# A change to a kernel

A Trainium2 kernel in raw Bass. Each change is traced through the code before it is run; then its result is given, and at the end why.

## The inputs

From the reference program:

~~~python
kernel_name = 'mk_gnn_resnorm_d4_gnn_r16_982e66'
~~~

The reference program's inputs, by name, type and shape:

~~~text
x: float32 [3125, 128]
src: int32 [103125]
dst: int32 [103125]
edge_type_3: int32 [103125]
L0_gnn_W: float32 [3, 128, 128]
L0_gnn_a_src: float32 [3, 128]
L0_gnn_a_dst: float32 [3, 128]
L0_gnn_b: float32 [3, 128]
L1_gnn_g_in: float32 [128]
L1_gnn_be_in: float32 [128]
L1_gnn_w1: float32 [128, 256]
L1_gnn_b1: float32 [256]
L1_gnn_g1: float32 [256]
L1_gnn_be1: float32 [256]
L1_gnn_w2: float32 [256, 128]
L1_gnn_b2: float32 [128]
L1_gnn_g2: float32 [128]
L1_gnn_be2: float32 [128]
L2_gnn_W: float32 [3, 128, 128]
L2_gnn_att_src: float32 [3, 4, 32]
L2_gnn_att_dst: float32 [3, 4, 32]
L2_gnn_bias: float32 [3, 128]
L2_gnn_rel_w: float32 [3]
L3_gnn_wq: float32 [128, 128]
L3_gnn_bq: float32 [128]
L3_gnn_wk: float32 [128, 128]
L3_gnn_bk: float32 [128]
L3_gnn_wv: float32 [128, 128]
L3_gnn_bv: float32 [128]
L3_gnn_wo: float32 [128, 128]
L3_gnn_bo: float32 [128]
L3_gnn_w1: float32 [128, 512]
L3_gnn_b1: float32 [512]
L3_gnn_w2: float32 [512, 128]
L3_gnn_b2: float32 [128]
L3_gnn_g1: float32 [128]
L3_gnn_be1: float32 [128]
L3_gnn_g2: float32 [128]
L3_gnn_be2: float32 [128]
~~~

## The kernel

This version passes the check below. Parts that the changes do not touch are left out, as marked.

~~~python
from contextlib import ExitStack
import concourse.bass as bass
from concourse import mybir
F32 = mybir.dt.float32
F16 = mybir.dt.float16
BF16 = mybir.dt.bfloat16
I32 = mybir.dt.int32
U32 = mybir.dt.uint32
ALU = mybir.AluOpType
ACT = mybir.ActivationFunctionType
AX = mybir.AxisListType
N = 3125
P = 125
NB = N // P
D = 128
PAD = 128
ROWS = 128
E = 103125
CH = P
NCH = E // CH
R = 3
DG = 5
NG = N // DG
GW = R * NB * DG
GE = GW + 1
SUB = 25
NSUB = E // SUB
ROW = CH // SUB
WIN = 2
STAGES = 3
# ... lines 31 to 47 left out
def prepare(nc, K, S):
    HEAD = 112
    CUT = 63
    SPLIT = (slice(0, HEAD), slice(HEAD, P))
    with ExitStack() as ctx:
        sb = lambda name, shape, dt: ctx.enter_context(nc.sbuf_tensor(name, shape, dt))
        ei = sb("ei", [P, 3, NCH], I32)
        ef = K.zT[0:P, 0:3 * NCH].rearrange("p (k c) -> p k c", k=3)
        q = sb("q", [P, NCH], F32)
        q5 = sb("q5", [P, NCH], F32)
        top = sb("subtop", [P, NCH // SUB], F32)
        shared_room = sb("above", [P, 10313], F32)
        above = shared_room[:].bitcast(F16)[:, 0:NCH // SUB * NG].rearrange("p (c g) -> p c g", c=NCH // SUB)
        ones = sb("ones16", [P, P], F16)
        picked = sb("picked", [P, P, DG], F32)
        gi = sb("gi", [P, DG], I32)
        gf = sb("gf", [P, DG], F32)
        gb = sb("gb", [P, DG], F32)
        wlo = sb("wlo", [P, DG], F32)
        need = sb("need", [P, DG], F32)
# ... lines 68 to 74 stand in the diff
        ki = sb("ki", [P, GE], I32)
        pi = sb("pi", [P, PAD, 2], I32)
        wt = sb("wt", [D, 6, D], F32)
# ... lines 78 to 88 stand in the diff
                for h in SPLIT:
                    sp.dma_start(ei[h, 1], K.dst_in.rearrange("(p c) -> p c", p=P)[h]).then_inc(dst_loaded, 16)
                for k, edges in ((0, K.src_in), (2, K.typ_in)):
                    for h in SPLIT:
                        sp.dma_start(ei[h, k], edges.rearrange("(p c) -> p c", p=P)[h]).then_inc(src_loaded, 16)
                sp.dma_start(K.cols[:], K.cols_in).then_inc(consts, 16)
                sp.dma_start(K.wext[:, :, 0:D], K.w_in.rearrange("k f j -> f k j")).then_inc(consts, 16)
                sp.dma_start(K.rows[:], K.rows_in.partition_broadcast(128)).then_inc(consts, 16)
                for h in SPLIT:
                    sp.dma_start(K.x[h], K.x_in.rearrange("(b p) f -> p b f", p=P)[h]).then_inc(consts, 16)
                sp.wait_ge(keys_ready, 2)
                for h in SPLIT:
                    sp.dma_start(K.edge_keys[:].rearrange("(p c) -> p c", p=P)[h],
                                 K.keys[h].rearrange("p c k -> p (c k)")).then_inc(keys_out, 16)
                sp.wait_ge(keys_out, 32)
                for dst, src in ((K.w1[:], K.w1_in.rearrange("f (j o) -> f j o", j=2)),
                                 (K.w2[:], K.w2_in.rearrange("(j f) o -> f j o", j=2)),
                                 (K.wqkv[:, 0:D], K.wq_in), (K.wqkv[:, D:2 * D], K.wk_in), (K.wqkv[:, 2 * D:3 * D], K.wv_in),
                                 (K.wo[:], K.wo_in), (K.fw1[:], K.fw1_in.rearrange("f (j o) -> f j o", j=4)),
                                 (K.fw2[:], K.fw2_in.rearrange("(j f) o -> f j o", j=4))):
                    sp.dma_start(dst, src).then_inc(weights, 16)
                sp.wait_ge(consts, 80)
                sp.wait_ge(weights, 128)
            @block.gpsimd
            def _(pool):
                pool.iota(si[:], [[1, P], [P, DG]], channel_multiplier=0).then_inc(iotas, 1)
                pool.memset(K.ident[:], 0.0).then_inc(cleared, 1)
                pool.memset(K.ident16[:], 0.0).then_inc(cleared, 1)
                pool.memset(K.zeros[:], 0.0).then_inc(made, 1)
                pool.wait_ge(cleared, 2)
                for mat in (K.ident, K.ident16):
                    pool.affine_select(out=mat[:], in_=mat[:], compare_op=ALU.not_equal, fill=1.0, base=0,
                                       pattern=[[-1, 128]], channel_multiplier=1).then_inc(made, 1)
                pool.iota(gi[:], [[P, DG]], channel_multiplier=1).then_inc(iotas, 1)
# ... lines 123 to 134 stand in the diff
            def _(v):
                link = Chain(v, own)
                fs, fd, ft = ef[:, 0], ef[:, 1], ef[:, 2]
                link(v.memset(ones[:], 1.0))
                v.wait_ge(iotas, 1)
                link(v.tensor_copy(order[:], si[:]))
                v.wait_ge(dst_loaded, 32)
                link(v.tensor_copy(fd, ei[:, 1]))
                link(v.tensor_scalar(q5[:], fd, -2.0, 1.0 / DG, ALU.add, ALU.mult))
                link(v.tensor_scalar(q5[:], q5[:], ROUND, None, ALU.add))
                link(v.tensor_scalar(q5[:], q5[:], -ROUND, None, ALU.add))
                v.wait_ge(src_loaded, 64)
                v.tensor_copy(ft, ei[:, 2]).then_inc(own, 1)
                link.n += 1
                link(v.tensor_copy(fs, ei[:, 0]))
# ... lines 150 to 152 left out
                v.scalar_tensor_tensor(K.keys[:, :, 0], q[:], -float(P), fs, ALU.mult, ALU.add).then_inc(keys_ready, 1)
                link(v.scalar_tensor_tensor(fd, q5[:], float(GW - DG), fd, ALU.mult, ALU.add))
                link(v.scalar_tensor_tensor(fd, ft, float(NB * DG), fd, ALU.mult, ALU.add))
                v.scalar_tensor_tensor(K.keys[:, :, 1], q[:], float(DG), fd, ALU.mult, ALU.add).then_inc(keys_ready, 1)
                link(v.tensor_reduce(top[:], q5[:].rearrange("p (c e) -> p c e", e=SUB), AX.X, ALU.max))
                for c in range(NCH // SUB):
                    v.tensor_scalar(above[:, c], order[:], top[:, c:c + 1], None, ALU.is_gt).then_inc(compared, 1)
                v.wait_ge(iotas, 5)
                link(v.tensor_copy(gf[:], gi[:]))
                link(v.tensor_scalar(gb[:], gf[:], float(GW), None, ALU.mult))
                v.tensor_copy(K.group_base[:], ti[:])
                v.tensor_copy(K.iota_col[:], ki[:])
                v.tensor_copy(K.iota_pair[:], pi[:])
                v.wait_ge(made, 3)
                v.wait_ge(counted, 2)
                for n, (c0, c1) in enumerate(((0, CUT), (CUT, P))):
                    v.tensor_tensor(picked[:, c0:c1], K.ps[0:P, 5 + n, 0:(c1 - c0) * DG].rearrange("p (c j) -> p c j", j=DG),
                                    K.ident[0:P, c0:c1].unsqueeze(2).to_broadcast([P, c1 - c0, DG]),
                                    ALU.mult).then_inc(own, 1)
                link.n += 2
                v.wait_ge(own, link.n)
                link(v.tensor_reduce(wlo[:], picked[:].rearrange("p c j -> p j c"), AX.X, ALU.add))
# ... lines 175 to 228 stand in the diff
                    for n, (c0, c1) in enumerate(((0, CUT), (CUT, P))):
                        ins = pe.matmul(K.ps[0:P, 5 + n, 0:(c1 - c0) * DG], ones[:], above[:, c, c0 * DG:c1 * DG],
# ... lines 231 to 247 stand in the diff
                            pe.transpose(K.ps[0:P, j, n * P:(n + 1) * P], win[:, j, w, :, k],
                                         K.ident[0:P, 0:P]).then_inc(turned, 1)
@phase
def count_edges(nc, K, S):
    OHS = 5
    SLOTS = 25
    STEPS = NCH // SLOTS
    HALVES = ((0, 13), (13, NB))
    ADDED = (3, 8, 13, 18, 23)
    with ExitStack() as ctx:
        sb = lambda name, shape, dt: ctx.enter_context(nc.sbuf_tensor(name, shape, dt))
        lo1 = sb("lo1", [P, P // DG, PAD, WIN], BF16)
        col1 = sb("col1", [P, SLOTS, GE], BF16)
        stage, total = K.stage, K.total
        lo_wide = lo1[:].rearrange("p s l w -> p (s l w)")[:, 0:SLOTS * PAD].rearrange("p (s l) -> p s l", l=PAD)
        (hot, counted, taken, summed, diag, wide_hot, wide_used, moved, turned) = (
            S("count_" + n) for n in ("hot", "counted", "taken", "summed", "diag",
                                      "wide_hot", "wide_used", "moved", "turned"))
        stored = K.stored
        def columns_of(eng, bank):
            eng.wait_ge(turned, min(4 * bank + 4, NB))
            w = min(4 * P, N - 4 * P * bank)
            return K.zT[:, 4 * P * bank:4 * P * bank + w], K.ps[:, bank, 0:w]
        with nc.Block() as block:
            @block.gpsimd
            def _(pool):
                with pool.Fori(0, NB) as i:
                    pool.wait_ge(moved, 5 * i + 7)
                    for own in [stage[0:P, bass.ds(i % STAGES, 1), r, bass.ds(i, 1), 0:P] for r in range(R)] + \
                            [total[0:P, bass.ds(i % 2, 1), bass.ds(i, 1), 0:P]]:
                        own = own.rearrange("p a h d -> p (a h) d")
                        pool.tensor_tensor(own, own, K.ident16[0:P, 0:P].unsqueeze(1), ALU.add).then_inc(diag, 1)
            @block.vector
            def _(v):
                wide = v.value_load(K.wide[0:1, 0:1], min_val=0, max_val=1)
                with v.If(wide < 1):
                    with v.Fori(0, NB) as i:
                        for b in range(P // DG):
                            v.wait_ge(counted, i * (P // DG) + b + 1)
                            if b % OHS == 0:
                                v.tensor_tensor(
                                    lo1[:, b:b + OHS], K.iota_pair[:].unsqueeze(1).to_broadcast([P, OHS, PAD, WIN]),
                                    K.window_lo[:, bass.ds(i * (P // DG) + b, OHS)].unsqueeze(2)
                                    .to_broadcast([P, OHS, PAD, WIN]), ALU.is_equal)
                            for w in range(WIN):
                                ins = v.tensor_scalar(
                                    col1[:, b % OHS * WIN + w], K.iota_col[:],
                                    K.window_col[:, bass.ds(i * (P // DG) + b, 1), w], None, ALU.is_equal)
# ... lines 296 to 312 left out
            def _(pe):
                pe.sem_inc(counted, OHS)
                pe.sem_inc(moved, 1)
                def add_up(i, n, own=True):
                    slot, q = (i % STAGES, n - 1) if own else ((i + STAGES - 1) % STAGES, 4)
                    pe.wait_ge(taken, i * (P // DG) + 5 * n + OHS)
                    pe.wait_ge(moved, 5 * i + n + 1)
                    for half, (h0, h1) in enumerate(HALVES):
                        for r in range(R):
                            ins = pe.matmul(K.ps[0:P, OHS + half, 0:(h1 - h0) * NB], K.ident16[0:P, 0:P],
                                            stage[0:P, bass.ds(slot, 1), r, h0:h1, bass.ds(25 * q, 25)]
                                            .rearrange("p a h d -> p (a h) d"), start=(r == 0), stop=(r == R - 1))
                    ins.then_inc(summed, 1)
                wide = pe.value_load(K.wide[0:1, 0:1], min_val=0, max_val=1)
                with pe.If(wide < 1):
                    with pe.Fori(0, NB) as i:
                        for b in range(P // DG):
                            s = b % OHS
                            pe.wait_ge(hot, i * (P // DG) + b + 1)
                            pe.wait_ge(taken, i * (P // DG) + b + 1)
                            for w in range(WIN):
                                ins = pe.matmul(K.ps[0:P, s, 0:GW], lo1[:, b, 0:P, w], col1[:, s * WIN + w, 0:GW],
                                                start=(w == 0), stop=(w == WIN - 1))
                            ins.then_inc(counted, 1)
                            if b in ADDED:
                                add_up(i, ADDED.index(b), own=(b != ADDED[0]))
                with pe.Else():
                    pe.sem_inc(wide_used, 1)
                    def five_groups(i):
                        for s in range(OHS):
                            pe.wait_ge(taken, i * OHS + s + 1)
                            pe.matmul(K.ps[:, s, :], K.zeros[0:P, 0:128], K.zeros[0:P], start=True, stop=True)
                            with pe.Fori(0, STEPS) as c:
                                pe.wait_ge(wide_hot, i * (OHS * STEPS) + s * STEPS + c + 1)
                                for w in range(SLOTS):
                                    ins = pe.matmul(K.ps[0:P, s, 0:GW], lo_wide[:, w, 0:P], col1[:, w, 0:GW],
                                                    start=False, stop=False, skip_group_check=True)
                                ins.then_inc(wide_used, 1)
                            pe.matmul(K.ps[:, s, 0:128], K.zeros[0:P, 0:128], K.zeros[0:P, 0:128], start=False, stop=False,
                                      skip_group_check=True).then_inc(counted, 1)
# ... lines 353 to 359 left out
                for n in range(NB):
                    if n == 4 * OHS:
                        pe.wait_ge(moved, 5 * NB + 2)
                    pe.transpose(K.ps[:, n // 4, (n % 4) * P:(n % 4 + 1) * P], K.x[:, n], K.ident[0:P, 0:P]
                                 ).then_inc(turned, 1)
            @block.scalar
            def _(act):
                act.sem_inc(taken, OHS)
                def move_total(i, n):
# ... lines 369 to 372 left out
                    for half, (h0, h1) in enumerate(HALVES):
                        ins = act.activation(total[0:P, bass.ds(slot, 1), h0:h1, 25 * q:25 * q + 25]
                                             .rearrange("p a h d -> p (a h) d"),
                                             K.ps[0:P, OHS + half, 0:(h1 - h0) * NB].rearrange("p (h d) -> p h d", d=NB),
                                             ACT.Copy)
                    ins.then_inc(moved, 1)
                with act.Fori(0, NB) as i:
                    act.wait_ge(stored, 64 * i + 64)
                    for b in range(P // DG):
                        act.wait_ge(counted, i * (P // DG) + b + 1 + OHS)
                        dst = stage[0:P, bass.ds(i % STAGES, 1), :, :, DG * b:DG * (b + 1)]
                        act.activation(dst.rearrange("p a r h d -> p (a r h) d"),
                                       K.ps[0:P, b % OHS, 0:GW].rearrange("p (x d) -> p x d", d=DG),
                                       ACT.Copy).then_inc(taken, 1)
# ... lines 387 to 389 left out
                for bank in range(1, 7, 2):
                    act.activation(*columns_of(act, bank), ACT.Copy)
            @block.sync
            def _(sp):
                sp.sem_inc(stored, 64 * STAGES)
                with sp.Fori(0, NB) as i:
                    sp.wait_ge(diag, 4 * i + 4)
                    sp.wait_ge(stored, 64 * i + 64 * STAGES)
                    for r in range(R):
                        sp.dma_start(K.counts[r, :, bass.ds(i, 1)].rearrange("p a h d -> p (a h d)"),
                                     stage[:, bass.ds(i % STAGES, 1), r].rearrange("p a h d -> p (a h d)")).then_inc(stored, 16)
                    sp.dma_start(K.counts_all[:, bass.ds(i, 1)].rearrange("p a h d -> p (a h d)"),
                                 total[:, bass.ds(i % 2, 1)].rearrange("p a h d -> p (a h d)")).then_inc(stored, 16)
@phase
def turn_to_columns(nc, K, S, tag, src, dst):
    turned = S(tag + "_turned")
    with nc.Block() as block:
        @block.tensor
        def _(pe):
            for k in range(NB):
                pe.transpose(K.ps[:, k // 4, (k % 4) * P:(k % 4 + 1) * P], src[0:P, k, 0:D],
                             K.ident[0:P, 0:P]).then_inc(turned, 1)
        def move(eng, bank):
            eng.wait_ge(turned, min(4 * bank + 4, NB))
            w = min(4 * P, N - 4 * P * bank)
            out, got = dst[:, 4 * P * bank:4 * P * bank + w], K.ps[:, bank, 0:w]
            return out, got
        @block.vector
        def _(v):
            for bank in range(0, 7, 2):
                out, got = move(v, bank)
                v.tensor_copy(out, got)
        @block.scalar
        def _(act):
            for bank in range(1, 7, 2):
                out, got = move(act, bank)
                act.activation(out, got, ACT.Copy)
@phase
def batch_norm(nc, K, S, tag, z, out, g=None, b=None, relu=False, rows=None, bias=None):
    with ExitStack() as ctx:
        sb = lambda name, shape, dt: ctx.enter_context(nc.sbuf_tensor(tag + name, shape, dt))
# ... lines 431 to 433 left out
        own, rstd, turned, filled_v, filled_a = (S(tag + "_" + n) for n in
                                                 ("own", "rstd", "turned", "filledv", "filleda"))
        with nc.Block() as block:
            def bank(eng, m):
                eng.wait_ge(turned, min(4 * m + 4, NB))
                w = min(500, N - 500 * m)
                return z[:, 500 * m:500 * m + w], K.ps[:, m, 0:w]
            if rows is not None:
                @block.tensor
                def _(pe):
                    for k in range(NB):
                        pe.transpose(K.ps[:, k // 4, (k % 4) * P:(k % 4 + 1) * P], rows[0:P, k, 0:D],
                                     K.ident[0:P, 0:P]).then_inc(turned, 1)
            @block.vector
            def _(v):
                link = Chain(v, own)
                for m in range(7):
                    if rows is not None and m % 2 == 0:
                        dst, got = bank(v, m)
                        v.tensor_scalar(dst, got, 1.0 if bias is None else bias, None,
                                        ALU.mult if bias is None else ALU.add).then_inc(filled_v, 1)
                        v.wait_ge(filled_v, m // 2 + 1)
                    elif rows is not None:
# ... lines 457 to 473 left out
            def _(act):
                if rows is not None:
                    for m in range(1, 7, 2):
                        dst, got = bank(act, m)
                        act.activation(dst, got, ACT.Identity, bias=0.0 if bias is None else bias).then_inc(filled_a, 1)
# ... lines 479 to 484 left out
def rows_norm(nc, K, S, tag, x, cols=None, dst=None, store=None):
    PIECES = ((0, 12), (12, 20), (20, NB))
    by_act = lambda k: k < 16 or k == 24
    with ExitStack() as ctx:
        sb = lambda name, shape, dt: ctx.enter_context(nc.sbuf_tensor(tag + name, shape, dt))
# ... lines 490 to 492 left out
        summed, added, own, known, rstd, scaled, by_a, by_v, turned, stored = (S(tag + "_" + n) for n in (
            "summed", "added", "own", "known", "rstd", "scaled", "bya", "byv", "turned", "stored"))
        done_a = lambda k: sum(by_act(i) for i in range(k))
        moved_by_act = lambda m: m % 2 == 1
        with nc.Block() as block:
            @block.tensor
            def _(pe):
                if cols is not None:
                    for k in range(NB):
                        out = K.ps[0:P, k // 4, k % 4 * D:(k % 4 + 1) * D]
                        pe.transpose(out, cols[:, k * P:(k + 1) * P], K.ident[:]).then_inc(summed, 1)
                if dst is not None:
                    for k0, k1 in PIECES:
                        pe.wait_ge(by_a, done_a(k1))
                        pe.wait_ge(by_v, k1 - done_a(k1))
                        for k in range(k0, k1):
                            pe.transpose(K.ps[:, k // 4, k % 4 * P:(k % 4 + 1) * P], x[:, k], K.ident[0:P, 0:P]
                                         ).then_inc(turned, 1)
            def column_move(m):
                w = min(4 * P, N - 4 * P * m)
                return dst[:, 4 * P * m:4 * P * m + w], K.ps[:, m, 0:w]
            @block.vector
            def _(v):
# ... lines 516 to 521 left out
                def statistics(p):
                    k0, k1 = PIECES[p]
                    for k in range(k0, k1):
                        if cols is not None and k % 4 == 0:
# ... lines 526 to 534 left out
                def scale(p):
# ... lines 536 to 540 left out
                    for k in range(k0, k1):
                        if not by_act(k):
                            v.tensor_scalar(x[:, k], x[:, k], mv[:, k, 0:1], mv[:, k, 1:2], ALU.subtract,
# ... lines 544 to 551 left out
                if dst is not None:
                    for m in range(7):
                        if not moved_by_act(m):
                            v.wait_ge(turned, min(4 * m + 4, NB))
                            v.tensor_copy(*column_move(m))
            @block.scalar
            def _(act):
# ... lines 559 to 566 left out
                if dst is not None:
                    for m in range(7):
                        if moved_by_act(m):
                            act.wait_ge(turned, min(4 * m + 4, NB))
                            act.activation(*column_move(m), ACT.Copy)
            if store is not None:
                @block.sync
                def _(sp):
                    rows = store.rearrange("(b p) f -> p b f", p=P)
                    for k0, k1 in PIECES:
                        sp.wait_ge(by_a, done_a(k1))
                        sp.wait_ge(by_v, k1 - done_a(k1))
                        for h in (slice(0, 112), slice(112, P)):
                            sp.dma_start(rows[h, k0:k1], x[h, k0:k1]).then_inc(stored, 16)
                    sp.wait_ge(stored, 32 * len(PIECES))
class Scores:
    def __init__(self, sb, S, H, F, hx, rooms, like=None):
# ... lines 584 to 606 left out
    def project(self, pe, K, k, bank=lambda b: b % 7, banks=7, room=lambda b: None):
# ... lines 608 to 613 left out
    def move_and_exp(self, act, K, bank=lambda b: b % 7):
        for b in range(NB):
            act.wait_ge(self.proj, b + 1)
            act.activation(self.hx[:, b, 0:self.W], K.ps[0:P, bank(b), 0:self.W], ACT.Copy).then_inc(self.projv, 1)
# ... lines 618 to 623 left out
    def high(self, act, q):
        s = slice(5 * q, 5 * q + 5)
        act.wait_ge(self.vals_ready, 4 * q + 4)
        act.activation(self.parts[:, s, :, 0], self.val[:, q % self.rooms].rearrange("p b h a f -> p b h (a f)"),
                       ACT.Copy).then_inc(self.part, 1)
    def factors(self, v, link):
# ... lines 630 to 636 left out
        v.tensor_reduce(gmax[:, 0, 0:H], a_s.rearrange("p b h -> p h b"), AX.X, ALU.max).then_inc(self.mx, 1)
        v.tensor_reduce(gmax[:, 0, H:H + 1], self.piece[:], AX.X, ALU.max).then_inc(self.mx, 1)
# ... lines 639 to 642 left out
        v.tensor_tensor(self.asg[:], a_s, G, ALU.subtract).then_inc(self.asr, 1)
# ... lines 644 to 669 left out
    def low(self, v, q):
        s = slice(5 * q, 5 * q + 5)
        v.wait_ge(self.part, q + 1)
        v.tensor_tensor(self.parts[:, s, :, 1], self.val[:, q % self.rooms].rearrange("p b h a f -> p b h (a f)"),
                        self.parts[:, s, :, 0], ALU.subtract).then_inc(self.ready, 1)
@phase
def layer_one(nc, K, S, tag, k, counts, bias, degree=False, behind_stores=False):
# ... lines 677 to 680 left out
    with ExitStack() as ctx:
        sb = lambda name, shape, dt: ctx.enter_context(nc.sbuf_tensor(tag + name, shape, dt))
# ... lines 683 to 702 left out
        (padded, mready, turns, below, masked, used, full, half, drained, root, divided, normed, turned, filled, rstd) = (
            S(tag + "_" + n) for n in ("padded", "mready", "turns", "below", "masked", "used", "full", "half", "drained",
# ... lines 705 to 710 left out
        with nc.Block() as block:
# ... lines 712 to 729 left out
            def _(act):
# ... lines 731 to 741 left out
                act.sem_inc(filled, 1)
                def fill(g):
                    act.wait_ge(turned, g + 2)
                    act.activation(K.zT[:, bass.ds(625 * g, 500)], K.ps[:, 5, 0:500], ACT.Identity, bias=bias)
                    act.activation(K.zT[:, bass.ds(625 * g + 500, 125)], K.ps[:, 6, 0:P], ACT.Identity, bias=bias
                                   ).then_inc(filled, 1)
                Q.move_and_exp(act, K)
                for m in range(7):
                    n = min(4, NB - 4 * m)
                    act.wait_ge(Q.adp, m + 1)
                    act.activation(ad[:, 4 * m:4 * m + n, 0:P], K.ps[0:P, m, 0:n * P].rearrange("p (b c) -> p b c", c=P),
                                   ACT.Copy).then_inc(Q.adt, 1)
# ... lines 754 to 786 left out
                act.wait_ge(filled, 6)
# ... lines 788 to 790 left out
            def _(v):
# ... lines 792 to 815 left out
                def divide(g):
# ... lines 817 to 821 left out
                    v.wait_ge(turned, g + 1)
                    v.tensor_tensor(z[:], num[:, :, 0:D], rden[:].unsqueeze(2).to_broadcast([P, 5, D]), ALU.mult
                                    ).then_inc(normed, 1)
                def statistics(g):
                    v.wait_ge(filled, g + 2)
# ... lines 827 to 881 left out
            def _(pe):
# ... lines 883 to 889 left out
                pe.sem_inc(turned, 1)
                def turn_back(g):
                    pe.wait_ge(normed, g + 1)
                    pe.wait_ge(filled, g + 1)
                    for b in range(5):
                        ins = pe.transpose(K.ps[:, 5 + b // 4, b % 4 * P:b % 4 * P + P], z[:, b], K.ident[0:P, 0:P])
                    ins.then_inc(turned, 1)
# ... lines 897 to 925 left out
def layer_heads(nc, K, S, k0):
# ... lines 927 to 935 left out
    with ExitStack() as ctx:
        sb = lambda name, shape, dt: ctx.enter_context(nc.sbuf_tensor("rel" + name, shape, dt))
# ... lines 938 to 951 left out
        for r in range(R):
# ... lines 953 to 955 left out
            (w.adst, w.ad_landed, w.masked, w.used, w.full, w.scaled, w.drained, w.mready, w.turns, w.divided, w.added) = (
                S(f"r{r}_" + n) for n in ("adst", "ad_landed", "masked", "used", "full", "scaled", "drained", "mready",
                                          "turns", "divided", "added"))
            rel.append(w)
        with nc.Block() as block:
# ... lines 961 to 973 left out
            def _(sp):
                for r, w in enumerate(rel):
# ... lines 976 to 987 left out
                    with sp.Fori(1, 5) as g:
                        slot, first = sp.snap(g % 2), sp.snap(5 * g)
                        made, had = sp.snap(25 * g + 1), sp.snap(16 * g)
                        ready_first(sp, slot, first, made, had)
                        sp.wait_ge(used, made)
# ... lines 993 to 1000 left out
            def _(act):
                def relation(r):
# ... lines 1003 to 1015 left out
                    for h in range(H):
                        act.wait_ge(Q.adp, h + 1)
                        act.activation(ad[:, 0, h].rearrange("p (b d) -> p b d", d=PAD)[:, :, 0:P], spread[:, h, :, 0:P],
                                       ACT.Copy).then_inc(Q.adt, 1)
# ... lines 1020 to 1025 left out
                    for s in range(NB):
# ... lines 1027 to 1029 left out
                        if s < 5:
                            b0, bank = ROUNDS[s]
                            act.wait_ge(Q.adp, 5 + s)
                            act.activation(adr[:, b0 - 5:b0 - 1, 0:P], K.ps[0:H, bank, 0:500]
                                           .rearrange("p (b c) -> p b c", c=P), ACT.Copy).then_inc(Q.adt, 1)
# ... lines 1035 to 1041 left out
            def _(v):
                def relation(r):
# ... lines 1044 to 1048 left out
                    def step(g, s):
# ... lines 1050 to 1059 left out
                        v.tensor_tensor(sel[:, s % 5, H - n:H], msk[:, s % 5, 0:n],
                                        c.unsqueeze(1).to_broadcast([P, n, 5, PAD]), ALU.min).then_inc(w.masked, 1)
# ... lines 1062 to 1070 left out
                    def drain(g):
                        for b in range(6):
# ... lines 1073 to 1076 left out
                            if b < 5:
                                v.tensor_tensor(tmp[:, b % 2].rearrange("p (x f) -> p x f", f=F),
                                                K.ps[0:P, b, 0:2 * HF].rearrange("p (x f) -> p x f", f=F),
                                                Q.c[:, bass.ds(5 * g + b, 1)].rearrange("p b h a -> p (b h a)").unsqueeze(2)
                                                .to_broadcast([P, 2 * H, F]), ALU.mult).then_inc(w.drained, 1)
# ... lines 1082 to 1091 left out
                    def divide(g):
                        v.wait_ge(w.divided, 3 * g + 2)
                        v.tensor_tensor(num[:, :, :, 0:32], num[:, :, :, 0:32],
                                        rden[:].unsqueeze(3).to_broadcast([P, 5, H, 32]), ALU.mult).then_inc(w.divided, 1)
# ... lines 1096 to 1204 left out
class Split:
# ... lines 1206 to 1210 left out
        self.own, self.greatest, self.known, self.scaling, self.part, self.ready = (S(tag + "_" + n) for n in (
            "own", "greatest", "known", "scaling", "part", "ready"))
# ... lines 1213 to 1215 left out
    def factors(self, v, link):
        m, factor = self.m, self.factor
        v.tensor_reduce(m[:, 0:1], self.piece[:], AX.X, ALU.max).then_inc(self.greatest, 1)
# ... lines 1219 to 1226 left out
    def high(self, act, q):
        s = slice(5 * q, 5 * q + 5)
        act.wait_ge(self.scaling, 1)
        act.activation(self.parts[:, s, 0, 0:D], self.val[:, s], ACT.Copy, scale=self.factor[:]).then_inc(self.part, 1)
    def low(self, v, q):
        s = slice(5 * q, 5 * q + 5)
        v.wait_ge(self.scaling, 2)
        v.wait_ge(self.part, q + 1)
        v.scalar_tensor_tensor(self.parts[:, s, 1, 0:D], self.val[:, s], self.factor[:], self.parts[:, s, 0, 0:D],
                               ALU.mult, ALU.subtract).then_inc(self.ready, 1)
@phase
def gather_rows(nc, K, S, tag, ct, parts, span, rows, terms=None):
    made, taken, used, full, drained = (S(tag + "_" + n) for n in ("made", "taken", "used", "full", "drained"))
    landed = [S(f"{tag}_landed{c}") for c in range(5)]
    with ExitStack() as ctx:
        sb = lambda name, shape, dt: ctx.enter_context(nc.sbuf_tensor(name, shape, dt))
        Q = Split(sb, S, tag, rows, parts, span)
        with nc.Block() as block:
# ... lines 1245 to 1260 left out
            def _(pe):
                if terms is None:
                    for k in range(NB):
                        pe.transpose(K.ps[0:P, k // 4, (k % 4) * D:(k % 4 + 1) * D], K.zT[:, k * P:(k + 1) * P],
                                     K.ident[:]).then_inc(made, 1)
                else:
                    for b in range(NB):
# ... lines 1268 to 1272 left out
                        ins.then_inc(made, 1)
# ... lines 1274 to 1294 left out
            def _(v):
                link = Chain(v, Q.own)
                v.sem_inc(drained, 5)
                if terms is None:
                    for bank in range(7):
                        b0, b1 = 4 * bank, min(4 * bank + 4, NB)
                        v.wait_ge(made, b1)
# ... lines 1302 to 1307 left out
                else:
                    for b in range(NB):
                        v.wait_ge(made, b + 1)
# ... lines 1311 to 1329 left out
def attend_to_keys(nc, K, S, tag, ct, parts, span, qkv, att):
# ... lines 1331 to 1335 left out
    with ExitStack() as ctx:
        sb = lambda name, shape, dt: ctx.enter_context(nc.sbuf_tensor(tag + name, shape, dt))
# ... lines 1338 to 1344 left out
        (turned, moved, used, cleared, own, mult, red, centred, exped, weighted, weighed, summed) = (
            S(tag + "_" + n) for n in ("turned", "moved", "used", "cleared", "own", "mult", "red", "centred", "exped",
                                       "weighted", "weighed", "summed"))
        made, taken, unit = (S(tag + "_" + n) for n in ("made", "taken", "unit"))
# ... lines 1349 to 1356 left out
        with nc.Block() as block:
            @block.sync
            def _(sp):
                for g in range(5):
                    sp.dma_start(ct[:, g], K.counts_all[:, 5 * g:5 * g + 5, 0:5]).then_inc(landed[g], 16)
                with sp.Fori(1, 5) as c:
                    for g in range(5):
                        sp.wait_ge(turned, 25 * c + 5 * g + 5)
# ... lines 1365 to 1376 left out
            def _(pe):
                for b in range(NB):
                    if b >= 8:
                        pe.wait_ge(taken, b - 7)
                    pe.matmul(K.ps[0:P, b % 8, 0:3 * D], K.zT[:, P * b:P * b + P], K.wqkv[:], start=True, stop=True
                              ).then_inc(made, 1)
                pe.wait_ge(cleared, 1)
# ... lines 1384 to 1386 left out
                pe.sem_inc(turned, 25)
                def turn(c, first):
                    for n in range(25 + LAG):
                        if n < 25:
# ... lines 1391 to 1397 left out
                            ins.then_inc(turned, 1)
# ... lines 1399 to 1420 left out
            def _(act):
                def move(c, n):
                    act.wait_ge(turned, 25 * c + n + 26)
                    act.wait_ge(used, 25 * c + n + 1)
                    act.activation(cT[:, n % 5, :, 0:P], T16[:, 5 + n % 3, 0:5 * PAD]
                                   .rearrange("p (b s) -> p b s", s=PAD)[:, :, 0:P], ACT.Copy).then_inc(moved, 1)
# ... lines 1427 to 1430 left out
                act.wait_ge(cleared, 1)
# ... lines 1432 to 1444 left out
            def _(v):
                v.tensor_scalar(minus[:], K.ident16[0:P, 0:P], -1.0, None, ALU.mult).then_inc(cleared, 1)
# ... lines 1447 to 1449 left out
                for b in range(NB):
                    v.wait_ge(made, b + 1)
# ... lines 1452 to 1461 left out
                def scores_of(c, earlier):
# ... lines 1463 to 1466 left out
                    for b in range(5):
                        v.wait_ge(red, 5 * c + b + 1)
                        v.tensor_tensor(pr[:, b].rearrange("p (h g d) -> p h g d", h=H, g=H),
# ... lines 1470 to 1472 left out
                                        .to_broadcast([P, H, H, DH]), ALU.mult).then_inc(mult, 1)
# ... lines 1474 to 1477 left out
                    for b in range(5):
                        v.wait_ge(mult, 5 * c + b + 1)
                        v.tensor_reduce(sc[:, b], pr[:, b].rearrange("p (h g d) -> p h g d", h=H, g=H),
                                        AX.X, ALU.add).then_inc(red, 1)
# ... lines 1482 to 1488 left out
                    v.tensor_tensor(sc, sc, m[:].unsqueeze(3).to_broadcast([P, 5, H, H]),
                                    ALU.subtract).then_inc(centred, 1)
# ... lines 1491 to 1493 left out
                    v.tensor_tensor(sc, sc, m[:].unsqueeze(3).to_broadcast([P, 5, H, H]), ALU.mult).then_inc(weighted, 1)
                    assert link.n == LINKS
                def sum_values(c, b, of):
                    v.tensor_reduce(att[:, 5 * c + b].rearrange("p (h d) -> p h d", h=H),
                                    of[:, b].rearrange("p (h d g) -> p h d g", h=H, d=DH),
                                    AX.X, ALU.add).then_inc(summed, 1)
# ... lines 1500 to 1550 left out
COL, NCOL = {}, 0
for _name, _n in COLS:
    COL[_name] = NCOL
# ... lines 1554 to 1559 left out
def build(nc, args, out):
    K = Names()
    K.src_in, K.dst_in, K.typ_in = (args[n] for n in ("src", "dst", "typ"))
    K.x_in, K.w_in, K.cols_in, K.rows_in = (args[n] for n in ("x_in", "w_in", "cols_in", "rows_in"))
    K.w1_in, K.w2_in, K.wq_in, K.wk_in = (args[n] for n in ("w1_in", "w2_in", "wq_in", "wk_in"))
    K.wv_in, K.wo_in, K.fw1_in, K.fw2_in = (args[n] for n in ("wv_in", "wo_in", "fw1_in", "fw2_in"))
    with ExitStack() as ctx:
        sb = lambda name, shape, dt: ctx.enter_context(nc.sbuf_tensor(name, shape, dt))
        S = lambda name: ctx.enter_context(nc.semaphore(name))
        col = lambda name, i=0: K.cols[:, COL[name] + i:COL[name] + i + 1]
        K.ps = ctx.enter_context(nc.psum_tensor("ps", [128, 8, 512], F32))
        K.counts = nc.dram_tensor("counts", [R, ROWS, NB, NB, PAD], F16)
        K.counts_all = nc.dram_tensor("counts_all", [ROWS, NB, NB, PAD], F16)
        K.edge_keys = nc.dram_tensor("edge_keys", [2 * E], F32)
        K.ad_rows = nc.dram_tensor("ad_rows", [4, NB, PAD], F32)
        K.x = sb("x", [P, NB, D], F32)
        K.zT = sb("zT", [D, N], F32)
        K.wext = sb("wext", [D, 6, D + 8], F32)
        K.cols = sb("cols", [D, NCOL], F32)
        K.rows = sb("rows", [128, NROW], F32)
        K.relw = sb("relw", [128, 6], F32)
        K.w1 = sb("w1", [D, 2, D], F32)
        K.w2 = sb("w2", [D, 2, D], F32)
        K.wqkv = sb("wqkv", [D, 3 * D], F32)
        K.wo = sb("wo", [D, D], F32)
        K.fw1 = sb("fw1", [D, 4, D], F32)
        K.fw2 = sb("fw2", [D, 4, D], F32)
        K.ident = sb("ident", [128, 128], F32)
        K.ident16 = sb("ident16", [128, 128], F16)
        K.zeros = sb("zeros", [ROWS, 512], BF16)
        K.dinv = sb("dinv", [P, NB], F32)
        K.dinv2 = sb("dinv2", [P, NB], F32)
        K.stored = S("stored")
        c0 = ctx.enter_context(ExitStack())
        K.stage = c0.enter_context(nc.sbuf_tensor("stage", [ROWS, STAGES, R, NB, PAD], F16))
        K.total = c0.enter_context(nc.sbuf_tensor("total", [ROWS, 2, NB, PAD], F16))
        with nc.cleanup_on_exit():
            with ExitStack() as c2:
                sb2 = lambda name, shape, dt: c2.enter_context(nc.sbuf_tensor(name, shape, dt))
# ... lines 1599 to 1614 left out
        with nc.cleanup_on_exit(), ExitStack() as c2:
            sb2 = lambda name, shape, dt: c2.enter_context(nc.sbuf_tensor(name, shape, dt))
# ... lines 1617 to 1634 left out
        with ExitStack() as c2:
            sb2 = lambda name, shape, dt: c2.enter_context(nc.sbuf_tensor(name, shape, dt))
            att = sb2("att3", [P, NB, D], F32)
# ... lines 1638 to 1657 left out
def kernel(**inputs):
# ... lines 1659 to 1673 left out
    cols = [i[k].reshape(-1, D) for k in (
# ... lines 1675 to 1689 left out
~~~

## The check

Each version is built for the chip and then run in the instruction-level simulator with its race detector on. The run must end, and the outputs must be finite and agree with the reference within bounds. A version can fail by a data race, a semaphore race, a deadlock, NaN or inf, wrong values, a read of memory that it has not written, or a refusal by the build. The simulator fills memory that was never written with NaN and refuses most reads of bytes that still belong to an earlier tile.

## Change 1, to the kernel above

~~~diff
--- before.py
+++ after.py
@@ -68,7 +68,7 @@
         rows = sb("rows_of", [P, DG], U32)
         win = shared_room[:, 0:DG * WIN * CH * 2].rearrange("p (j w e k) -> p j w e k", j=DG, w=WIN, e=CH)
         seen = sb("seen", [P, DG, WIN * CH], F16)
-        found = sb("found", [P, 4], F32)
+        found = sb("found", [P, 4 + 2 * DG], F32)
         ti = sb("ti", [P, NG], I32)
         si = sb("si", [P, NG], I32)
         order = sb("order", [P, NG], F16)
@@ -78,11 +78,16 @@
         a = sb("a", [D, 6, 8], F32)
         m = sb("relm", [128, 2], F32)
         (dst_loaded, src_loaded, weights, consts, cleared, made, iotas, own, keys_ready, keys_out, compared, counted,
-         shared, need_ready, rows_ready, gathered, based, turned, filled, wturned, wmoved, scored,
+         shared, need_ready, rows_ready, based, turned, filled, wturned, wmoved, scored,
          relw_ready, relw_exp) = (S("prep_" + n) for n in
             ("dstin", "srcin", "weights", "consts", "cleared", "made", "iotas", "own", "keysr", "keyso", "compared",
-             "counted", "shared", "need", "rowsr", "gath", "based", "turned", "filled", "wturned",
+             "counted", "shared", "need", "rowsr", "based", "turned", "filled", "wturned",
              "wmoved", "scored", "relwr", "relwexp"))
+        gathered = [S(f"prep_gathered{j}") for j in range(DG)]
+        def window_moves(j):
+            got = K.ps[0:P, j, 0:2 * WIN * P].rearrange("p (w k g) -> p w k g", w=WIN, k=2)
+            return [(dst[:, P * j:P * j + P].rearrange("p g w -> p w g"), got[:, :, k])
+                    for k, dst in enumerate((K.window_lo, K.window_col))]
         with nc.Block() as block:
             @block.sync
             def _(sp):
@@ -123,12 +128,26 @@
                 pool.iota(ti[:], [[GW, NG]], channel_multiplier=0).then_inc(iotas, 1)
                 pool.iota(ki[:], [[1, GE]], channel_multiplier=0).then_inc(iotas, 1)
                 pool.iota(pi[:], [[1, PAD], [0, 2]], channel_multiplier=0).then_inc(iotas, 1)
+                pool.wait_ge(consts, 80)
+                pool.memset(a[:], 0.0).then_inc(cleared, 1)
+                pool.wait_ge(cleared, 3)
+                for l in range(3):
+                    pool.tensor_copy(a[:, l, 0:2], K.cols[:, COL["a"] + 2 * l:COL["a"] + 2 * l + 2]).then_inc(filled, 1)
+                    pool.wait_ge(filled, l + 1)
+                for r in range(R):
+                    for h in range(4):
+                        part = slice(32 * h, 32 * h + 32)
+                        for side in range(2):
+                            c = COL["att"] + 2 * r + side
+                            pool.tensor_copy(a[part, 3 + r, 4 * side + h:4 * side + h + 1],
+                                             K.cols[part, c:c + 1]).then_inc(filled, 1)
+                            pool.wait_ge(filled, 3 + 8 * r + 2 * h + side + 1)
                 pool.wait_ge(rows_ready, 1)
                 pool.wait_ge(keys_out, 32)
                 for j in range(DG):
                     pool.indirect_dma_start(win[:, j].rearrange("p w e k -> p (w e k)"), None,
                                             K.edge_keys[:].rearrange("(n e) -> n e", e=2 * SUB),
-                                            bass.IndirectOffsetOnAxis(rows[:, j:j + 1], 0)).then_inc(gathered, 16)
+                                            bass.IndirectOffsetOnAxis(rows[:, j:j + 1], 0)).then_inc(gathered[j], 16)
                 pool.wait_ge(need_ready, 1)
                 pool.partition_all_reduce(found[:, 3:4], found[:, 2:3], P, bass.bass_isa.ReduceOp.add).then_inc(shared, 1)
             @block.vector
@@ -175,54 +194,63 @@
                 link(v.tensor_scalar(need[:], wlo[:], float(NSUB - WIN * ROW), None, ALU.min))
                 v.tensor_copy(rows[:], need[:]).then_inc(rows_ready, 1)
                 v.wait_ge(consts, 80)
-                link(v.memset(a[:], 0.0))
-                for l in range(3):
-                    v.tensor_copy(a[:, l, 0:2], K.cols[:, COL["a"] + 2 * l:COL["a"] + 2 * l + 2]).then_inc(filled, 1)
-                for r in range(R):
-                    for h in range(4):
-                        part = slice(32 * h, 32 * h + 32)
-                        for side in range(2):
-                            c = COL["att"] + 2 * r + side
-                            v.tensor_copy(a[part, 3 + r, 4 * side + h:4 * side + h + 1],
-                                          K.cols[part, c:c + 1]).then_inc(filled, 1)
-                for n in range(2):
-                    v.wait_ge(wturned, 3 * n + 3)
-                    v.tensor_copy(wt[:, 3 * n:3 * n + 3], K.ps[:, n, 0:3 * D].rearrange("p (k f) -> p k f", f=D)
-                                  ).then_inc(wmoved, 1)
                 link(v.tensor_copy(K.relw[:, 0:3], K.rows[:, ROW_RELW:ROW_RELW + 3]))
                 link(v.tensor_reduce(m[:, 0:1], K.relw[:, 0:3], AX.X, ALU.max))
                 v.tensor_scalar(K.relw[:, 0:3], K.relw[:, 0:3], m[:, 0:1], None, ALU.subtract).then_inc(relw_ready, 1)
+                v.wait_ge(scored, 6)
+                v.tensor_copy(K.wext[:, :, D:D + 8], K.ps[:, 7, 0:48].rearrange("p (k a) -> p k a", a=8)
+                              )
                 v.wait_ge(relw_exp, 1)
                 link(v.tensor_reduce(m[:, 0:1], K.relw[:, 3:6], AX.X, ALU.add))
                 link(v.reciprocal(m[:, 1:2], m[:, 0:1]))
                 v.tensor_scalar(K.relw[:, 3:6], K.relw[:, 3:6], m[:, 1:2], None, ALU.mult)
-                v.wait_ge(scored, 6)
-                v.tensor_copy(K.wext[:, :, D:D + 8], K.ps[:, 7, 0:48].rearrange("p (k a) -> p k a", a=8))
-                v.wait_ge(gathered, 16 * DG)
-                cols = win.rearrange("p j w e k -> p j (w e) k")[:, :, :, 1]
-                ins = v.tensor_tensor(cols, cols, gb[:].unsqueeze(2).to_broadcast([P, DG, WIN * CH]), ALU.subtract)
-                ins.then_inc(based, 1)
-                v.wait_ge(based, 1)
-                link(v.tensor_scalar(seen[:], cols, float(GW), None, ALU.is_lt, ALU.add, accum_out=found[:, 0:1]))
-                link(v.tensor_scalar(seen[:], cols, 0.0, None, ALU.is_lt, ALU.add, accum_out=found[:, 1:2]))
+                def move_even(j):
+                    v.wait_ge(turned, 2 * WIN * (j + 1))
+                    for dst, got in window_moves(j):
+                        v.tensor_copy(dst, got)
+                for j in range(DG):
+                    v.wait_ge(gathered[j], 16)
+                    cols = win[:, j].rearrange("p w e k -> p (w e) k")[:, :, 1]
+                    v.tensor_scalar(cols, cols, gb[:, j:j + 1], None, ALU.subtract).then_inc(based, 1)
+                    v.wait_ge(based, j + 1)
+                    link(v.tensor_scalar(seen[:, j], cols, float(GW), None, ALU.is_lt, ALU.add,
+                                         accum_out=found[:, 4 + j:5 + j]))
+                    link(v.tensor_scalar(seen[:, j], cols, 0.0, None, ALU.is_lt, ALU.add,
+                                         accum_out=found[:, 4 + DG + j:5 + DG + j]))
+                    if j in (1, 3):
+                        move_even(j - 1)
+                for side in range(2):
+                    ins = v.tensor_reduce(found[:, side:side + 1], found[:, 4 + DG * side:4 + DG * side + DG], AX.X, ALU.add)
+                link(ins)
                 v.tensor_tensor(found[:, 2:3], found[:, 0:1], found[:, 1:2], ALU.subtract).then_inc(need_ready, 1)
-                for j in range(DG):
-                    v.wait_ge(turned, 2 * WIN * (j + 1))
-                    got = K.ps[0:P, j, 0:2 * WIN * P].rearrange("p (w k g) -> p w k g", w=WIN, k=2)
-                    for k, dst in enumerate((K.window_lo, K.window_col)):
-                        v.tensor_copy(dst[:, P * j:P * j + P].rearrange("p g w -> p w g"), got[:, :, k])
+                move_even(4)
                 v.wait_ge(shared, 1)
                 v.tensor_scalar(K.wide[0:1, :], found[0:1, 3:4], float(E), None, ALU.is_lt)
             @block.scalar
             def _(act):
-                act.wait_ge(made, 1)
-                for tile in (K.stage[:].rearrange("p a r h d -> p (a r h d)"), K.total[:].rearrange("p a h d -> p (a h d)")):
+                def clear(tile):
                     tile = tile.rearrange("p (n w) -> p n w", w=320)
                     act.activation(tile, K.zeros[:, 0:320].unsqueeze(1).to_broadcast([ROWS, tile.shape[1], 320]), ACT.Copy)
+                act.wait_ge(made, 1)
+                clear(K.stage[:].rearrange("p a r h d -> p (a r h d)"))
+                for n in range(2):
+                    act.wait_ge(wturned, 3 * n + 3)
+                    act.activation(wt[:, 3 * n:3 * n + 3], K.ps[:, n, 0:3 * D].rearrange("p (k f) -> p k f", f=D),
+                                   ACT.Copy).then_inc(wmoved, 1)
                 act.wait_ge(relw_ready, 1)
                 act.activation(K.relw[:, 3:6], K.relw[:, 0:3], ACT.Exp).then_inc(relw_exp, 1)
+                clear(K.total[:].rearrange("p a h d -> p (a h d)"))
+                for j in (1, 3):
+                    act.wait_ge(turned, 2 * WIN * (j + 1))
+                    for dst, got in window_moves(j):
+                        act.activation(dst, got, ACT.Copy)
             @block.tensor
             def _(pe):
+                pe.wait_ge(made, 3)
+                pe.wait_ge(consts, 80)
+                for k in range(6):
+                    pe.transpose(K.ps[:, k // 3, (k % 3) * D:(k % 3 + 1) * D], K.wext[:, k, 0:D],
+                                 K.ident[:]).then_inc(wturned, 1)
                 pe.wait_ge(own, 1)
                 for c in range(NCH // SUB):
                     pe.wait_ge(compared, c + 1)
@@ -231,17 +259,12 @@
                                         start=(c == 0), stop=(c == NCH // SUB - 1))
                         if c == NCH // SUB - 1:
                             ins.then_inc(counted, 1)
-                pe.wait_ge(made, 3)
-                pe.wait_ge(consts, 80)
-                for k in range(6):
-                    pe.transpose(K.ps[:, k // 3, (k % 3) * D:(k % 3 + 1) * D], K.wext[:, k, 0:D],
-                                 K.ident[:]).then_inc(wturned, 1)
                 pe.wait_ge(filled, 27)
                 pe.wait_ge(wmoved, 2)
                 for k in range(6):
                     pe.matmul(K.ps[:, 7, 8 * k:8 * k + 8], wt[:, k], a[:, k], start=True, stop=True).then_inc(scored, 1)
-                pe.wait_ge(based, 1)
                 for j in range(DG):
+                    pe.wait_ge(based, j + 1)
                     for w in range(WIN):
                         for k in range(2):
                             n = 2 * w + k
~~~

### Trace

Step 1. The diff, hunk by hunk.
- `found` grows from 4 to 14 F32 columns.
- `gathered` becomes five semaphores, one per j. `window_moves(j)` names bank j and the window slices.
- Pool gains the memset of `a` and its 27 copies, with waits on `consts`, `cleared` and `filled`. Each gather increments `gathered[j]`.
- Vector loses the fill of `a` and the `wt` moves. The `wext` move goes before the `relw_exp` wait. Base subtraction and counting run per j, two reduces are added, and only banks 0, 2, 4 are moved.
- Scalar clears `stage`, moves `wt` from banks 0 and 1, does the Exp, clears `total`, then moves banks 1 and 3.
- PE does the six `wext` transposes before the counting matmuls, and waits `based` j+1 per j.

Step 2. `found` indices. DG = 5, so the width is 4 + 10 = 14. The first count writes column 4+j, which is 4 to 8; the second writes 9+j, which is 9 to 13. The reduce for side 0 reads 4:9 into column 0, and side 1 reads 9:14 into column 1. Columns 2 and 3 are kept for the difference and the Pool sum. All ten partials are written before the reduces.

Step 3. Space and semaphores. `found` grows by 40 bytes per partition and there are four more semaphores. The left-out allocations prevent a full total of either, and nothing printed shows an exhausted limit.

Step 4. Filling `a` on Pool. The earlier `cleared` increments are two, so the memset of `a` makes 3, and `pool.wait_ge(cleared, 3)` orders it before the copies. `K.cols` is loaded: `consts` receives cols, w, rows and two parts of x, 5 × 16 = 80. The first three copies raise `filled` to 3. For r=0, h=0, side=0 the wait is 4; for r=1, h=2, side=1 it is 3+8+4+1+1 = 17; the last, r=2, h=3, side=1, is 3+16+6+1+1 = 27. PE waits for 27. Could different Q7 cores disagree on the memset? The Trainium skill's GPSIMD page says consecutive Pool instructions are no barrier between cores; here every copy is followed by a completion wait. SBUF operands only, both F32, so the engine may take them.

Step 5. `wext` transposes. They need ident (`made` 3) and `wext` (`consts` 80), and both waits moved with them. k = 0..2 go to bank 0, 3..5 to bank 1. Scalar waits `wturned` 3 and reads bank 0 while PE may write bank 1, then waits 6 and reads bank 1 while PE writes banks 5 and 6. Scalar reads columns 0:384 of each bank, all written. Does a later PE write meet these reads? Bank 0 is written again by the window transposes only after `pe.wait_ge(wmoved, 2)`. `wt` is read by the scoring matmuls after that same wait.

Step 6. Cycle check.
- PE first waits on Pool constants and DMA. The sync engine issues all `consts` transfers before it waits on `keys_ready`, so this is satisfied.
- PE then waits on `compared` from Vector, which needs only iotas and edge loads by then.
- Vector reaches `counted` 2, then `rows_ready`, then `relw_ready`, then `scored` 6. That needs `filled` 27 and `wmoved` 2.
- Pool makes `filled` before waiting on `rows_ready`. Scalar makes `wmoved` before waiting on `relw_ready`.
- Scalar's Exp follows `relw_ready`, which Vector gives before its `scored` wait; `relw_exp` is then met. No circle exists.

Step 7. The `wext` move. Vector reads bank 7 after `scored` 6, when all six matmuls are finished. It writes columns D:D+8, while the transposes read 0:D and were finished before `wturned` 6, hence before `wmoved` 2. The six starts write disjoint columns without further accumulation.

Step 8. `above` and `win` share `shared_room`. Could a gather overwrite `above` while PE still reads it? Gathers wait on `rows_ready`, which Vector raises after `counted` 2. Each of the two last matmuls, c = 32, increments `counted`, and matmuls complete in program order. The removed waits do not touch this path.

Step 9. Per-gather semaphores. Gather j adds 16 to its own `gathered[j]`, and Vector waits 16. A full 16 means the data landed, and separate semaphores prevent a later gather's increments from filling an earlier count. Vector for j=0 writes only `win[:, 0]`, while later gathers write other j regions: 2×125×2 = 500 words each, disjoint.

Step 10. `based`. Its value after j is j+1. PE at j=0 waits 1, at j=2 waits 3, at j=4 waits 5. The k=0 words come from the gather, and `based` j+1 follows the wait on `gathered[j]`, so both halves are covered. The counting reads `cols` beside PE's reads, which conflict with nothing. `gb[:, j:j+1]` is an F32 [P,1] scalar, written under a link. The subtraction has the former broadcast's values: partition p, group j. Each half of `seen` is written twice, with a link between.

Step 11. `turned`. Four transposes per j give 4, 8, 12, 16, 20. `move_even(0)` runs after based=2 and needs 4; `move_even(2)` runs after based=4 and needs 12; `move_even(4)` needs 20 with based=5. Scalar waits 8 and 16 for banks 1 and 3. No circular need arises at j=1 or j=3.

Step 12. Banks and window destinations. Can Scalar and Vector touch one bank? Vector owns 0, 2, 4 and Scalar 1, 3, while PE is past a bank once its count is met. Window slices `P*j:P*j+P` are disjoint. Scalar may read PSUM, and Copy preserves these integers like the Vector copy before the output cast. The window dtype is in left-out lines, but the output tile is unchanged. Count_edges is a later Block.

Step 13. The two reduces share one link on the second. Column 0 relies on the first having completed. The Trainium skill describes the Vector queue as strict FIFO, and the added completion wait is on the later reduce; the stale hazard it gives is for a consumer with no semaphore or intervening operation. Here there are both before the subtraction reads column 0. `need_ready` then orders Pool's read of column 2, and `shared` its column 3 for Vector.

Step 14. Clearing. `stage` and `total` are both still cleared from `K.zeros` after `made` 1, which the zeros memset gives first. Nothing printed in this Block reads them. Delaying `total` until after Exp only changes time.

Step 15. Weighing. No printed access is left unordered, and the counts all meet. The riskiest new access is PE reusing banks 0 and 1 after Scalar's `wt` moves, closed by `pe.wait_ge(wmoved, 2)`; second is column 0 of `found`, closed by the link on the later reduce. Unseen allocations and semaphore totals remain a small risk. The forecast is a pass.

Verdict before the run: it passes the check (chance of passing: 88 in 100).

### Result

The version passed the check. It also gave the right result on a Trainium2 chip.

## Why change 1 passed

A near version failed with a data race:

~~~text
RaceCondition: Serialization hazard (Pool instruction with Q7 core 2 reading SBUF partitions 32-47 then Pool instruction with Q7 core 0 reading SBUF partitions 32-47): the earlier instruction is Pool instruction #19 and engine Pool is only synchronized with Pool instructions through #16 when the current instruction issues; two Q7 cores both reading, or both writing, the same 16 SBUF partitions at the same time can corrupt data and hang the Pool engine (seen on trn2 hardware). Make the Pool engine wait for the earlier instruction's completion before it issues the current one.
Earlier instruction:
[cut]
~~~

From that version to this one:

~~~diff
--- before.py
+++ after.py
@@ -134,4 +134,5 @@
                 for l in range(3):
                     pool.tensor_copy(a[:, l, 0:2], K.cols[:, COL["a"] + 2 * l:COL["a"] + 2 * l + 2]).then_inc(filled, 1)
+                    pool.wait_ge(filled, l + 1)
                 for r in range(R):
                     for h in range(4):
@@ -141,4 +142,5 @@
                             pool.tensor_copy(a[part, 3 + r, 4 * side + h:4 * side + h + 1],
                                              K.cols[part, c:c + 1]).then_inc(filled, 1)
+                            pool.wait_ge(filled, 3 + 8 * r + 2 * h + side + 1)
                 pool.wait_ge(rows_ready, 1)
                 pool.wait_ge(keys_out, 32)
~~~

The rule, from the message, is that two Q7 cores must not read, or write, the same 16 SBUF partitions at once. Cores are counted from each operand's start partition.

The easiest place to break is the new Pool fill of `a`. The `l` copies start at partition 0, so core 2 serves 32-47. The copies with `part = slice(32 * h, 32 * h + 32)` at h=1 start at 32, so core 0 serves 32-47. Both read `K.cols`.

The near version had neither wait inside the fill and failed on "core 2 reading SBUF partitions 32-47 then ... core 0". The message, as far as it is printed, does not name the operands; #19 is likely a full-height `l` copy, the later one the h=1 copy.

`pool.wait_ge(filled, l + 1)` reaches 3 before any partial copy. The first wait in the second loop reaches 4, still before h=1, so either added line alone would order this pair (not run). The partial copies use only cores 0 and 1, always on the same partitions for a given h. `pool.wait_ge(cleared, 3)` orders the memset. This version passed the check and gave the right result on the chip.

On PE, `pe.wait_ge(wmoved, 2)` protects banks 0 and 1, and `pe.wait_ge(based, j + 1)` protects each window.

The trace in hindsight. The forecast was right. Step 4 decided it: it found the completion waits after every Pool copy and computed 4, 17 and 27 correctly. It reasoned from cores being no barrier, and did not work out that a copy starting at partition 32 puts core 0 where core 2 of a full-height copy works; the lines it named close that as well.

Step 10 is false in "Each half of `seen` is written twice": `seen[:, j]` is one of five slices, and each slice is written twice.

Steps 3 and 12 rested partly on left-out allocations and the window dtype. The pass settles that the build found room and that the values are right.

To carry over. When elementwise copies move to Pool and mix operands starting at partition 0 with operands starting at 32, 64 or 96, map each copy's Q7 cores from its own start partition.
